# A change to a kernel

A Trainium2 kernel in raw Bass. Each change is traced through the code before it is run; then its result is given, and at the end why.

## The kernel

This version passes the check below. Parts that the changes do not touch are left out, as marked.

~~~python
from contextlib import ExitStack
import numpy as np
import concourse.bass as bass
from concourse import mybir
ACT = mybir.ActivationFunctionType
ALU = mybir.AluOpType
AX = mybir.AxisListType
F32 = mybir.dt.float32
BF16 = mybir.dt.bfloat16
I32 = mybir.dt.int32
P = 128
B = 4
S = 1024
D = 128
T = B * S
TILES = T // P
# ... lines 17 to 79 left out
class Kept:
    LOADS = 8 + 2 * (5 + 14) + 5 + 3
    def __init__(self, nc, ctx, early):
# ... lines 83 to 112 left out
        self.token_rows = s.sb("token_rows", [P, TILES, D])
# ... lines 114 to 960 left out
def phase_window_attention(nc, s, kept, layer, x_pad, x_out_d, start, arrived, landing, following):
    NT = S // P
    RING = 4
    with s.ctx:
# ... lines 965 to 982 left out
        ET = s.sb("ET", [P, 2, PAIRS, P])
        OT = s.sb("OT", [P, PAIRS, P])
        Y = start.Y
        pS = [s.ps(f"pS{u}", [P, 2, PAIRS, P]) for u in range(2)]
        pQK = s.ps("pQK", [P, 2, INNER])
        pV = s.ps("pV", [P, INNER])
        pO = s.ps("pO", [P, PAIRS, P])
        mhalf_set = s.sem("mhalf_set")
        cleared, least_set = s.sem("cleared"), s.sem("least_set")
        h_in, turned, ht_ready = start.h_in, start.turned, start.ht_ready
        x_in, stored = s.sems("x_in"), landing.sems
        (qk_made, v_made, v_ready, v_low, v_high, squared, summed, clamped, inv_ready, spun,
         added, rotated, qk_turned, q_ready, k_ready, scored, biased, weighed, ot_ready, y_made, y_ready) = (
            s.sem(n) for n in "qk_made v_made v_ready v_low v_high squared summed clamped inv_ready spun "
            "added rotated qk_turned q_ready k_ready scored biased weighed ot_ready y_made y_ready".split())
        exped, inverted, scaled, e_turned, et_ready = (s.sems(n) for n in "exped inverted scaled e_turned et_ready".split())
        half_d = WD // 2
        class Tile:
            def __init__(self, k):
                self.k, self.u, self.ring = k, k % 2, k % RING
            def live(self):
                return 0 <= self.k < TILES
            def per(self, d):
                return self.k // d
            def to(self, offset):
                return Tile(self.k + offset)
            def row(self):
                return self.k // NT, self.k % NT
        def reach(eng, sem, count):
            if count > 0:
                eng.wait_ge(sem, count)
        def steps(eng, step, before, after, lead=None):
            for n in range(-before, TILES + after):
                step(Tile(n))
                if lead:
                    lead(n)
        def run(t, *ops):
            for op, offset, *rest in ops:
                tile = t.to(offset)
                if tile.live():
                    op(tile, *rest)
        def heads(v):
            return v.rearrange("p (h d) -> p h d", d=WD)
        def over_heads(v):
            return v.rearrange("p (h a) -> p h a", a=1).broadcast_to([P, 2 * WH, WD])
        with nc.Block() as block:
            @block.sync
            def _(sp):
                def load_h(t):
                    reach(sp, turned, t.to(-RING).k + 1)
                    b, i = t.row()
                    for half in range(2):
                        cols = slice(half * D // 2, (half + 1) * D // 2)
                        sp.dma_start(Hs[:, t.ring, cols], x_pad[b, bass.ds(i * P + 1 - half, P), cols]).then_inc(h_in[t.ring], 16)
                def load_x(t):
                    reach(sp, y_ready, t.to(-2).k + 1)
                    b, i = t.row()
                    sp.dma_start(X[:, t.u, :], x_pad[b, bass.ds(i * P + 1, P), :]).then_inc(x_in[t.u], 16)
                def store(t):
                    sp.wait_ge(y_ready, t.k + 1)
                    b, i = t.row()
                    sp.dma_start(x_out_d[b, bass.ds(i * P, P), :], Y[:, t.u, :]).then_inc(stored[t.u], 16)
                arrived.all(sp)
                def step(t):
                    run(t, (load_x, 0), (store, -2), (load_h, RING))
                def lead(n):
                    if n == 15:
                        for u in range(2):
                            sp.wait_ge(stored[u], 16 * 4)
                        following.load(sp)
                steps(sp, step, 0, 2, lead)
            @block.tensor
            def _(pe):
                def turn(t):
                    if t.k == 0:
                        return
                    pe.wait_ge(h_in[t.ring], 32 * (t.per(RING) + 1))
                    reach(pe, v_ready, t.k - 1)
                    reach(pe, ht_ready, t.k)
                    nc.tensor.transpose(pV[:, 0:P], Hs[:, t.ring, :], ident[:, :]).then_inc(turned, 1)
# ... lines 1063 to 1068 stand in the diff
                def v(t):
                    pe.wait_ge(ht_ready, t.k + (2 if t.to(1).live() else 1))
                    reach(pe, v_ready, t.k)
                    nc.tensor.matmul(pV[:, :], HT[:, t.u, :], wqkv[:, 2 * INNER:3 * INNER], start=True, stop=True).then_inc(v_made, 1)
                def turn_c(t):
                    pe.wait_ge(rotated, t.k + 1)
                    for half in range(2):
                        reach(pe, et_ready[half], t.k - 1)
                    for z in range(2):
                        for p in range(PAIRS):
                            last = nc.tensor.transpose(pS[t.u][:, z, p, :], C[:, t.u, z, p * P:(p + 1) * P], ident[:, :])
                    last.then_inc(qk_turned, 1)
                def score(t):
                    if t.k == 0:
                        pe.wait_ge(cleared, 2)
                    pe.wait_ge(q_ready, t.k + 1)
                    pe.wait_ge(k_ready, t.k + 1)
                    for w in range(2):
                        for r in range(2):
                            rows, queries = slice(WD * r, WD * r + WD), slice(WINDOW * w, WINDOW * w + WINDOW)
                            sees = mask[rows, min(t.k % NT, 1), w:w + 1, :].broadcast_to([WD, PAIRS, P])
                            nc.tensor.matmul(pS[t.u][queries, r, :, :], ident16[rows, rows], sees, start=True, stop=False, skip_group_check=True)
                    for p in range(PAIRS):
                        for w in range(2):
                            for r in range(2):
                                rows = slice(WD * r, WD * r + WD)
                                blocks = KT[rows, p].rearrange("p w u c -> p (w u) c")
                                other = 2 + (t.u if w else 1 - t.u)
                                keys = blocks[:, t.u:other + 1:other - t.u, :]
                                last = nc.tensor.matmul(pS[t.u][WINDOW * w:WINDOW * w + WINDOW, r, p, :].rearrange("p (b c) -> p b c", c=WINDOW),
                                                        QT[rows, p, WINDOW * w:WINDOW * w + WINDOW], keys,
                                                        start=False, stop=True, skip_group_check=True)
                    last.then_inc(scored, 1)
                def turn_e(t, r):
                    pe.wait_ge(scaled[r], t.k + 1)
                    for p in range(PAIRS):
                        last = nc.tensor.transpose(pS[t.u][:, r, p, :], E[:, r, p, :], ident[:, :])
                    last.then_inc(e_turned[r], 1)
                def weigh(t):
                    for r in range(2):
                        pe.wait_ge(et_ready[r], t.k + 1)
                    pe.wait_ge(v_low, t.k + 1)
                    reach(pe, v_high, t.k)
                    reach(pe, y_ready, t.k)
                    for p in range(PAIRS):
                        for w, values in ((0, VA), (1, V)):
                            for r in range(2):
                                cols = slice((2 * p + r) * WD, (2 * p + r + 1) * WD)
                                queries = slice(WINDOW * w, WINDOW * (w + 1))
                                last = nc.tensor.matmul(pO[WD * r:WD * r + WD, p, queries], values[:, t.u, cols], ET[:, r, p, queries],
                                                        start=True, stop=True)
                    last.then_inc(weighed, 1)
                def project(t):
                    pe.wait_ge(ot_ready, t.k + 1)
                    for p in range(PAIRS):
                        last = nc.tensor.matmul(pO[:, 0, :], OT[:, p, :], wo[:, p, :], start=(p == 0), stop=(p == PAIRS - 1))
                    last.then_inc(y_made, 1)
                def step(t):
                    run(t, (turn_c, 0), (turn, 2), (project, -2), (qk, 2), (score, 0), (turn_e, -1, 0), (turn_e, -1, 1), (v, 1), (weigh, -1))
# ... lines 1128 to 1133 stand in the diff
            def _(act):
                def take_h(t):
                    if t.k == 0:
                        return
                    act.wait_ge(turned, t.k + 1)
                    reach(act, v_made, t.k - 1)
                    reach(act, qk_made, t.k - 1)
                    nc.scalar.copy(HT[:, t.u, :], pV[:, 0:P]).then_inc(ht_ready, 1)
                def square(t):
                    act.wait_ge(qk_made, t.k + 1)
                    reach(act, summed, t.k)
                    nc.scalar.activation(SQ[:, :, :], pQK[:, :, :], ACT.Square).then_inc(squared, 1)
                def take_q(t):
                    act.wait_ge(qk_turned, t.k + 1)
                    reach(act, scored, t.k)
                    nc.scalar.copy(QT[:, :, :], pS[t.u][:, 0, :, :]).then_inc(q_ready, 1)
                def take_k(t):
                    act.wait_ge(qk_turned, t.k + 1)
                    reach(act, scored, t.k)
                    nc.scalar.copy(KT[:, :, :, t.u, :], pS[t.u][:, 1, :, :].rearrange("p a (w c) -> p a w c", w=2)).then_inc(k_ready, 1)
                def take_o(t):
                    act.wait_ge(weighed, t.k + 1)
                    reach(act, y_made, t.k)
                    nc.scalar.copy(OT[:, :, :], pO[:, :, :]).then_inc(ot_ready, 1)
                def exp(t, r):
                    act.wait_ge(biased, t.k + 1)
                    reach(act, inverted[r], t.k)
                    for p in range(PAIRS):
                        i = PAIRS * r + p
                        last = nc.scalar.activation(pS[t.u][:, r, p, :], pS[t.u][:, r, p, :], ACT.Exp, bias=nb[:, t.u, i:i + 1],
                                                    accum_out=tot[:, i:i + 1])
                    last.then_inc(exped[r], 1)
                def take_et(t, r):
                    act.wait_ge(e_turned[r], t.k + 1)
                    reach(act, weighed, t.k)
                    nc.scalar.copy(ET[:, r, :, :], pS[t.u][:, r, :, :]).then_inc(et_ready[r], 1)
                def keep_low(t):
                    act.wait_ge(v_ready, t.k + 1)
                    reach(act, weighed, t.k - 1)
                    nc.scalar.copy(VA[0:WINDOW, t.u, :], V[0:WINDOW, t.u, :]).then_inc(v_low, 1)
                def keep_high(t):
                    if t.to(1).live():
                        act.wait_ge(v_ready, t.k + 1)
# ... lines 1177 to 1183 stand in the diff
            def _(pool):
                nc.gpsimd.memset(KT[:, :, 1, 1, :], 0.0).then_inc(cleared, 1)
                nc.gpsimd.memset(VA[:, 0, :], 0.0).then_inc(cleared, 1)
                nc.gpsimd.memset(sums[:, :, 1], 1e-24).then_inc(least_set, 1)
                nc.gpsimd.memset(mhalf[:, :], -0.5).then_inc(mhalf_set, 1)
                pool.wait_ge(mhalf_set, 1)
                def add(t):
                    pool.wait_ge(spun, 2 * (t.k + 1))
                    nc.gpsimd.tensor_tensor(C[:, t.u, :, :], C[:, t.u, :, :], N[:, t.u, :, :], ALU.add).then_inc(added, 1)
                def scale(t):
                    pool.wait_ge(inv_ready, t.k + 1)
                    pool.wait_ge(added, t.k + 1)
                    c = heads(C[:, t.u, :, :].rearrange("p z c -> p (z c)"))
                    nc.gpsimd.tensor_tensor(c, c, over_heads(inv[:, :]), ALU.mult).then_inc(rotated, 1)
                def root(t):
                    pool.wait_ge(clamped, t.k + 1)
                    reach(pool, rotated, t.k)
                    nc.gpsimd.tensor_tensor(inv[:, :], ss[:, :], mhalf[:, :], ALU.pow).then_inc(inv_ready, 1)
                def step(t):
                    run(t, (scale, 1), (add, 2), (root, 2))
                def lead(n):
                    if n in (22, 27):
                        following.power(pool, (n - 22) // 5)
                following.halves(pool)
                steps(pool, step, 2, 0, lead)
# ... lines 1209 to 1215 stand in the diff
                    tc = tab[:, 2 * z, bass.ds(t.k % NT, 1), :]
                    ts = tab[:, 2 * z + 1, bass.ds(t.k % NT, 1), :]
                    nc.vector.tensor_tensor(cos, src, tc.broadcast_to([P, WH, WD]), ALU.mult)
                    for f in range(2):
                        mine, other = slice(f * half_d, (f + 1) * half_d), slice((1 - f) * half_d, (2 - f) * half_d)
                        last = nc.vector.tensor_tensor(sin[:, :, mine], src[:, :, other], ts[:, :, mine].broadcast_to([P, WH, half_d]), ALU.mult)
                    last.then_inc(spun, 1)
                def sum_squares(t):
                    dve.wait_ge(squared, t.k + 1)
                    reach(dve, clamped, t.k)
                    nc.vector.tensor_reduce(sums[:, :, 0], SQ[:, :, :].rearrange("p z (h d) -> p (z h) d", h=WH), AX.X, ALU.add).then_inc(summed, 1)
                def clamp(t):
                    if t.k == 0:
                        dve.wait_ge(least_set, 1)
                    dve.wait_ge(summed, t.k + 1)
                    reach(dve, inv_ready, t.k)
                    nc.vector.tensor_reduce(ss[:, :], sums[:, :, :], AX.X, ALU.max).then_inc(clamped, 1)
                def take_v(t):
                    dve.wait_ge(v_made, t.k + 1)
                    reach(dve, weighed, t.k - 1)
                    reach(dve, v_low, t.k - 1)
                    reach(dve, v_high, t.k - 1)
                    nc.vector.tensor_copy(V[:, t.u, :], pV[:, :]).then_inc(v_ready, 1)
                def bias(t):
                    dve.wait_ge(scored, t.k + 1)
                    for r in range(2):
                        reach(dve, exped[r], t.k - 1)
                    nc.vector.tensor_reduce(nb[:, t.u, :], pS[t.u][:, :, :, :].rearrange("p r a t -> p (r a) t"), AX.X, ALU.max, negate=True)\
                        .then_inc(biased, 1)
                def scale_e(t, r):
                    dve.wait_ge(exped[r], t.k + 1)
                    reach(dve, e_turned[r], t.k)
                    sl = slice(PAIRS * r, PAIRS * (r + 1))
                    nc.vector.reciprocal(rec[:, sl], tot[:, sl]).then_inc(inverted[r], 1)
                    dve.wait_ge(inverted[r], t.k + 1)
                    nc.vector.tensor_tensor(E[:, r, :, :], pS[t.u][:, r, :, :], rec[:, sl].rearrange("p (h a) -> p h a", a=1).broadcast_to([P, PAIRS, P]), ALU.mult)\
                        .then_inc(scaled[r], 1)
                def add_x(t):
                    dve.wait_ge(y_made, t.k + 1)
                    dve.wait_ge(x_in[t.u], 16 * (t.per(2) + 1))
                    reach(dve, stored[t.u], 16 * t.per(2))
                    nc.vector.tensor_tensor(Y[:, t.u, :], pO[:, 0, :], X[:, t.u, :], ALU.add).then_inc(y_ready, 1)
                def step(t):
                    run(t, (bias, 0), (spin, 2, 1), (take_v, 1), (sum_squares, 2), (clamp, 2), (scale_e, 0, 0), (add_x, -1), (scale_e, 0, 1),
                        (spin, 3, 0))
                def lead(n):
                    c, part = (n - 20) // 5, (n - 20) % 5
                    if 0 <= c < 2 and part == 0:
                        following.begin_stats(dve, c)
                    if 0 <= c < 2 and part == 1:
                        following.end_stats(dve, c)
                    if 0 <= c < 2 and part > 2:
                        following.normalise(dve, c, slice(2 * (part - 3), 2 * (part - 2)))
                    if n == TILES - 1:
                        following.take(dve, pQK[:, 0, :])
                steps(dve, step, 3, 1, lead)
class FfnStart:
    def __init__(self, nc, s, room, h_pad, residuals, own, b2r):
        self.nc, self.h_pad, self.residuals, self.own, self.b2r = nc, h_pad, residuals, own, b2r
        self.room = room
        self.h_in, self.x_in = s.sems("h_in"), s.sems("x_in")
        self.mhalf_set, self.in_step, self.stats_passed = s.sem("mhalf_set"), s.sem("in_step"), s.sem("stats_passed")
        self.var_in, self.rstd_in, self.h_normed, self.turned, self.ht_ready = (
            s.sem(n) for n in ("var_in", "rstd_in", "h_normed", "turned", "ht_ready"))
    @staticmethod
    def rows(x, n):
        return x.rearrange("b (c t p) d -> b c p t d", t=CT, p=P)[n // (S // CH), n % (S // CH)]
    def load_h(self, sp, n):
        if n >= 2:
            sp.wait_ge(self.turned, n - 1)
        for half in range(2):
            cols = slice(half * D // 2, (half + 1) * D // 2)
            sp.dma_start(self.room["H"][:, n % 2, :, cols], self.rows(self.h_pad[:, 1 - half:1 - half + S, cols], n))\
                .then_inc(self.h_in[n % 2], 16)
    def load_x(self, sp, n):
        for r, x in enumerate(self.residuals):
            sp.dma_start(self.room[f"X{r}"][:, n % 2], self.rows(x, n)).then_inc(self.x_in[n % 2], 16)
    def load(self, sp):
        for n in range(2):
            self.load_h(sp, n)
# ... lines 1296 to 1331 left out
    def turn(self, pe, bank, ident, n=0):
# ... lines 1333 to 1338 left out
    def take(self, dve, bank, n=0):
# ... lines 1340 to 1361 left out
    def turn(self, pe, bank, ident, n=0):
# ... lines 1363 to 1367 left out
    def take(self, dve, bank, n=0):
# ... lines 1369 to 1405 left out
            def reach(eng, sem, count):
                if count > 0:
                    eng.wait_ge(sem, count)
# ... lines 1409 to 1606 left out
    def turn(self, pe, bank, c=0):
# ... lines 1608 to 1613 left out
    def take(self, act, bank, c=0):
# ... lines 1615 to 1628 left out
def phase_l1_attention(nc, s, kept, start, following):
# ... lines 1630 to 1635 left out
    with s.ctx:
# ... lines 1637 to 1668 left out
        def reach(eng, sem, count):
            if count > 0:
                eng.wait_ge(sem, count)
# ... lines 1672 to 1675 left out
        def run(b, *ops):
            for op, j, offset, *rest in ops:
                if 0 <= b + offset < B:
                    op(Chunk(b + offset, j), *rest)
        with nc.Block() as block:
            @block.gpsimd
            def _(pool):
# ... lines 1683 to 1721 left out
                def step(b):
                    run(b, (power_in, 0, 2), (add_q, 0, 1), (add_k, 0, 1), (square_k, 0, 1), (add_q, 1, 1), (power_in, 1, 2), (add_k, 1, 1),
# ... lines 1724 to 1727 left out
            def _(pe):
# ... lines 1729 to 1808 left out
                def step(b):
                    run(b, (turn_h, 0, 1), (make_q, 0, 1), (make_kv, 0, 1), (turn_h, 1, 1), (read_out, 0, 0, 0), (form, 0, 1, 0),
# ... lines 1811 to 1825 left out
            def _(act):
# ... lines 1827 to 1834 left out
                def take_h(m):
# ... lines 1836 to 1867 left out
                def step(b):
                    run(b, (take_h, 0, 1), (take_out, 0, 0, 0), (take_v, 0, 1), (take_h, 1, 1), (take_out, 0, 0, 1), (take_form, 0, 1, 0),
# ... lines 1870 to 1877 left out
            def _(dve):
# ... lines 1879 to 1934 left out
                def step(b):
                    run(b, (stats_in, 0, 2), (spin_q, 0, 1), (spin_k, 0, 1), (stats_in, 1, 2), (divide, 0, 0, 0), (divide, 0, 0, 1),
# ... lines 1937 to 1943 left out
def build(nc, a, out):
# ... lines 1945 to 1950 left out
    with ExitStack() as ctx:
# ... lines 1952 to 1957 left out
        with ExitStack() as ctx0:
            s0 = Scope(nc, ctx0, "l0")
            v_all = kept.token_rows
            attn = s0.sb("attn", [P, TILES, D])
            buffers = 4
            operands = ([s0.sb(f"Q{j}", [P, 2, GB, S // 2], BF16) for j in range(buffers)],
                        [s0.sb(f"K{j}", [P, GB, S], BF16) for j in range(buffers)],
                        [s0.sb(f"V{j}", [P, TILES, VW]) for j in range(buffers)])
# ... lines 1966 to 1972 left out
        with ExitStack() as rooms:
# ... lines 1974 to 1977 left out
            for layer in range(2):
# ... lines 1979 to 1981 left out
                mid_landed = Landing(shores, f"w{layer}_stored", TILES // 2)
# ... lines 1983 to 2044 left out
~~~

## The check

Each version is built for the chip and then run in the instruction-level simulator with its race detector on. The run must end, and the outputs must be finite and agree with the reference within bounds. A version can fail by a data race, a semaphore race, a deadlock, NaN or inf, wrong values, a read of memory that it has not written, or a refusal by the build. The simulator fills memory that was never written with NaN and refuses most reads of bytes that still belong to an earlier tile.

## Change 1, to the kernel above

~~~diff
--- before.py
+++ after.py
@@ -1063,6 +1063,7 @@
                 def qk(t):
                     pe.wait_ge(ht_ready, t.k + 1)
                     reach(pe, spun, 2 * t.k)
+                    reach(pe, squared, t.k)
                     for z in range(2):
                         last = nc.tensor.matmul(pQK[:, z, :], HT[:, t.u, :], wqkv[:, z * INNER:(z + 1) * INNER], start=True, stop=True)
                     last.then_inc(qk_made, 1)
@@ -1128,6 +1129,7 @@
                 def lead(n):
                     if n == TILES - 1:
                         pe.wait_ge(spun, 2 * TILES)
+                        pe.wait_ge(squared, TILES)
                         following.turn(pe, pQK[:, 0, :], ident)
                 steps(pe, step, 2, 2, lead)
             @block.scalar
@@ -1177,7 +1179,7 @@
                         reach(act, weighed, t.k)
                         nc.scalar.copy(VA[WINDOW:P, 1 - t.u, :], V[WINDOW:P, t.u, :]).then_inc(v_high, 1)
                 def step(t):
-                    run(t, (take_q, 1), (take_h, 3), (take_k, 1), (exp, 0, 1), (square, 3), (keep_low, 0), (keep_high, 0), (take_et, 0, 0),
+                    run(t, (take_q, 1), (take_h, 3), (take_k, 1), (exp, 0, 1), (keep_low, 0), (square, 3), (keep_high, 0), (take_et, 0, 0),
                         (take_et, 0, 1), (exp, 1, 0), (take_o, 0))
                 steps(act, step, 3, 0)
             @block.gpsimd
@@ -1209,7 +1211,7 @@
             @block.vector
             def _(dve):
                 def spin(t, z):
-                    dve.wait_ge(squared, t.k + 1)
+                    dve.wait_ge(qk_made, t.k + 1)
                     reach(dve, qk_turned, t.k - 1)
                     reach(dve, added, t.k - 1)
                     src, cos, sin = heads(pQK[:, z, :]), heads(C[:, t.u, z, :]), heads(N[:, t.u, z, :])
~~~

### Trace

1. The diff, hunk by hunk.
 - `qk` gains `reach(pe, squared, t.k)` before the two matmuls into `pQK`.
 - PE `lead` gains `pe.wait_ge(squared, TILES)` before `following.turn` writes `pQK[:, 0, :]`.
 - ACT `step` moves `(keep_low, 0)` ahead of `(square, 3)`; it touches `V`, `VA`, `v_low`, `SQ`, `pQK` and `squared`.
 - DVE `spin` waits `qk_made >= t.k + 1` instead of `squared >= t.k + 1`; it reads `pQK[:, z, :]` and writes `C` and `N`.

2. `qk`: is `pQK` overwritten before both readers finish? For tile 5, `qk` waits for `spun >= 10` (both halves of tiles 0 to 4) and now `squared >= 5` (squares of tiles 0 to 4). Both increments sit on the reading instructions, so the write-after-read on each side is ordered. For tile 0, `reach` skips both, and nothing of this phase has read `pQK` yet. This wait replaces the old chain through `spin`.

3. Tail: at n = 31 PE waits `spun >= 64` and `squared >= 32`. There are 32 tiles, one `squared` and two `spun` increments each, so both counts are reached exactly. `following.turn` therefore follows the last readers.

4. ACT order: can `keep_low` before `square` close a cycle? In ACT step n, `keep_low(n)` waits `v_ready >= n + 1`, produced by `take_v(n)` in DVE step n-1 from `v(n)` in PE step n-1. Neither needs `square(n+3)`. Its other wait, `weighed >= n - 1`, comes from `weigh(n-2)` in PE step n-1. `square(n+3)` needs `qk(n+3)` in PE step n+1, which needs `take_h(n+3)` earlier in ACT step n, `spun >= 2(n+3)` from DVE step n, and `square(n+2)` from ACT step n-1.

5. Trips. At n = -3 only `take_h(0)` (returns) and `square(0)` are live on ACT; `square(0)` waits for `qk(0)`, in PE step -2, whose `ht_ready` is the start's. At n = 10, `keep_low(10)` precedes `square(13)`, and DVE's `spin(13,0)` needs `qk(13)` in PE step 11. At n = 31, `keep_low(31)` runs and `square(34)` is dead. Every arrow leads to earlier work, so no hang appears.

6. `spin`: does dropping `squared` expose data? `qk_made >= t.k + 1` rises on the second matmul. The Trainium skill says matmuls complete in program order, so both halves are written. `C` and `N` keep `qk_turned` and `added` as guards. `sum_squares` retains its own `squared` wait for `SQ`. Values are sound, and each semaphore still has one incrementing engine.

7. What did the old wait hold apart besides data? `square` is `nc.scalar.activation(SQ[:, :, :], pQK[:, :, :], ACT.Square)`, ScalarE reading both halves of `pQK`. `spin` reads `pQK[:, z, :]` on VectorE. Formerly `squared >= t.k + 1` placed every `spin` of the tile after `square`. Now both start on `qk_made >= t.k + 1` and neither waits for the other.

8. Do they share a bank? `pQK` is `[P, 2, INNER]`. `INNER` is not printed, but `C[..., p * P:(p + 1) * P]` over `PAIRS` gives INNER = PAIRS * 128. With PAIRS = 4 each half is 2048 bytes, one bank, and the total is 2+2 for `pS`, 2 for `pQK`, 1 for `pV`, 1 for `pO`: 8 banks. Whatever the size, `square` covers all the bytes `spin` reads, on all 128 partitions, so bank and quadrant coincide.

9. Is read against read harmless? The skill's PSUM page says no: a ScalarE read and a VectorE read in one bank and quadrant at once raise `PSUM_COLLISION`, and the readers mostly get wrong data. For tile 13, `spin(13,0)` ends DVE step 10 and `square(13)` is in ACT step 10; both can be released by the same `qk_made` value 14. `spin(13,1)` in DVE step 11 has no wait on `square(13)` either.

10. Can another edge order them? `reach(pe, squared, t.k)` holds PE for the next tile only, and `sum_squares(t)` comes after `spin(t,1)` on DVE. `spin(0,0)` is DVE's first instruction here, so nothing precedes it. The pair stays unordered for every tile. Elsewhere the kernel keeps ScalarE and VectorE apart in `pS`: `scale_e(t, r)` waits `exped[r]`.

11. Weighing: new counts, order and values hold. The fault is the unordered two-engine access to `pQK`, exposed from tile 0. The remaining doubt is whether the simulator's detector reports two reads as a bank conflict. The forecast is failure by a PSUM bank conflict between `square` and `spin`.

Verdict before the run: it fails with a data race (chance of passing: 25 in 100).

### Result

The version failed with a data race.

~~~text
PsumBankConflict: PSUM bank conflict (core 0): Activation READ(w0_pQK) and the earlier DVE READ(w0_pQK) both use PSUM bank 4, partitions 0-31, and nothing orders them: the earlier instruction is DVE instruction #1255 and engine Activation is only synchronized with DVE instructions through #1252.
Prior Instruction I-16542 : DVE TensorTensor out=[dt.float32@w0_N_set+32:[[2048, 128], [64, 8], [1, 32]]] in=[dt.float32@w0_pQK_set:[[1024, 128], [64, 8], [1, 32]], dt.float32@early_tab0_set+544:[[2048, 128], [0, 8], [1, 32]]] op=AluOpType.mult  update:S[w0_spun]++1
Current Instruction I-15010 : ACT Activation wait:S[w0_qk_made]>=1 out=[dt.float32@w0_SQ_set:[[1024, 128], [1, 1024]]] in=[dt.float32@w0_pQK_set:[[1024, 128], [1, 1024]], 0, 1, 0] func=ActivationFunctionType.Square  update:S[w0_squared]++1
~~~

## Trying a fix

Step 7 found it: Activation I-15010, waiting w0_qk_made>=1, is square(0); DVE #1255, writing N+32 and raising w0_spun, ends spin(0,0). Activation knows DVE only through #1252. Bank 4 needs an edge between them; placing it in square keeps spin free of squared.

~~~diff
--- before.py
+++ after.py
@@ -1145,4 +1145,5 @@
                     act.wait_ge(qk_made, t.k + 1)
                     reach(act, summed, t.k)
+                    act.wait_ge(spun, 2 * (t.k + 1))
                     nc.scalar.activation(SQ[:, :, :], pQK[:, :, :], ACT.Square).then_inc(squared, 1)
                 def take_q(t):
~~~

Both spins of a tile now finish before square reads pQK, and qk's wait on squared keeps the next tile's spins behind it. The risk is a deadlock: square(n+3) in ACT step n needs spin(n+3,1) in DVE step n+1, behind bias(n+1). That needs take_q, take_k and exp(n,1), all earlier in ACT step n, so no cycle appears. A hidden conflict or an edge in the left-out following methods remains possible. Chance of passing: 85 in 100.

The patched version passed the check.

The run confirms that the added `spun` wait removes the conflict and that the new ACT order ends; the patched version was not run on a chip. It cures the fault and keeps every line of the change. It gives up `square` starting on `qk_made`: both spins of a tile now come first. The wait could instead stand in `spin`, on `squared`, at the price of the change's earlier release.

## Why change 1 failed

The deciding rule is on the Trainium skill's PSUM page: two engines on one bank and quadrant must be ordered, two reads included. Before the change, `dve.wait_ge(squared, t.k + 1)` in `spin` supplied that order, since `squared` rises when the ScalarE read completes.

A chip would be exposed too: overlapping ScalarE and VectorE reads raise `PSUM_COLLISION`, mostly with wrong data. This kernel on a chip: not run.

The trace in hindsight. The forecast before the first run was right, and for the right cause. Steps 7 to 9 decided it, and they hold.

Step 8 inferred PAIRS = 4 from unprinted constants; the message's 1024 elements per partition confirm INNER = 512 and two banks for `pQK`. Step 5 left `ht_ready` for tile 0 to the unprinted start. The result settles step 11's doubt: the detector does report two unordered reads of one bank. It also confirms step 10 for tile 0. The moved `keep_low` of steps 4 and 5 stays in the patched version, so that order ends without deadlock in the simulator, there with the added `spun` wait in `square`.

To carry over. When a change drops the wait that put one engine's access to a PSUM bank and quadrant after another engine's access to it, check that some other wait still orders the two, even when both only read; correct data and protected overwrites are not enough.
